# A change to a kernel

A Trainium2 kernel in Tile for eight cores. Each change is traced through the code before it is run; then its result is given, and at the end why.

## The inputs

From the reference program:

~~~python
kernel_name = 'mk_metaformer_d1_conv_nchw256_r4_0c400a'
_drawn_inputs = setup_float32
def setup_float32(seed: int=0):
    np.random.seed(seed)
    _w = jnp.asarray
    def _rec_inputs():
        import jax
        import jax.numpy as jnp
        _gk = jax.random.key(0)
        x = -0.0003957 + 1 * jax.random.normal(jax.random.fold_in(_gk, 1), (16, 64, 56, 56), jnp.float32)
        return x
    x = _rec_inputs()
    def _L0_conv_setup():
        import jax, jax.numpy as jnp
        import numpy as np
        B, C, H, W = (16, 64, 56, 56)
        K = 7
        G = 16
        RR = 4
        CR = C // RR
        EPS = 1e-05
        key = jax.random.key(0)
        ks = jax.random.split(key, 7)
        s1 = 1.0 / np.sqrt(C)
        s2 = 1.0 / np.sqrt(CR)
        return {'x': jax.random.normal(ks[0], (B, C, H, W), jnp.float32), 'w1': jax.random.uniform(ks[1], (CR, C), jnp.float32, -s1, s1), 'b1': jax.random.uniform(ks[2], (CR,), jnp.float32, -s1, s1), 'gamma': jnp.ones((CR,), jnp.float32), 'beta': jnp.zeros((CR,), jnp.float32), 'w2': jax.random.uniform(ks[3], (K * K * G, CR), jnp.float32, -s2, s2), 'b2': jax.random.uniform(ks[4], (K * K * G,), jnp.float32, -s2, s2)}
    _L0_conv_all = _L0_conv_setup()
    _L0_conv_in = {k: v for k, v in _L0_conv_all.items() if k in ('w1', 'b1', 'gamma', 'beta', 'w2', 'b2')}
    del _L0_conv_all
    def _L0_ffn_setup():
        import jax, jax.numpy as jnp
        import numpy as np
        TOP_K = 2
        key = jax.random.key(0)
        ks = jax.random.split(key, 4)
        B, L, D, H, E = (8, 1024, 64, 256, 8)
        s = 0.02
        return {'x': jax.random.normal(ks[0], (B, L, D), jnp.float32), 'Wg': jax.random.normal(ks[1], (D, E), jnp.float32) * s, 'bg': jnp.zeros((E,), jnp.float32), 'W1': jax.random.normal(ks[2], (E, D, H), jnp.float32) * s, 'b1': jnp.zeros((E, H), jnp.float32), 'W2': jax.random.normal(ks[3], (E, H, D), jnp.float32) * s, 'b2': jnp.zeros((E, D), jnp.float32)}
    _L0_ffn_all = _L0_ffn_setup()
    _L0_ffn_in = {k: v for k, v in _L0_ffn_all.items() if k in ('Wg', 'bg', 'W1', 'b1', 'W2', 'b2')}
    del _L0_ffn_all
    return {'x': x, 'L0_conv_w1': _L0_conv_in['w1'], 'L0_conv_b1': _L0_conv_in['b1'], 'L0_conv_gamma': _L0_conv_in['gamma'], 'L0_conv_beta': _L0_conv_in['beta'], 'L0_conv_w2': _L0_conv_in['w2'], 'L0_conv_b2': _L0_conv_in['b2'], 'L0_ffn_Wg': _L0_ffn_in['Wg'], 'L0_ffn_bg': _L0_ffn_in['bg'], 'L0_ffn_W1': _L0_ffn_in['W1'], 'L0_ffn_b1': _L0_ffn_in['b1'], 'L0_ffn_W2': _L0_ffn_in['W2'], 'L0_ffn_b2': _L0_ffn_in['b2']}
def setup_float32(seed=0):
    import zlib
    import numpy as np
    out = dict(_drawn_inputs(seed))
    spreads = {'L0_conv_gamma': (1.0, 0.2),
     'L0_conv_beta': (0.0, 0.1),
     'L0_ffn_bg': (0.0, 0.496),
     'L0_ffn_b1': (0.0, 0.8),
     'L0_ffn_b2': (0.0, 0.368)}
    factors = {'L0_conv_b1': 8.0, 'L0_ffn_Wg': 2.804, 'L0_ffn_W1': 8.0, 'L0_ffn_W2': 7.475}
    for name, (base, spread) in spreads.items():
        noise = np.random.default_rng([zlib.crc32(name.encode()), seed]).standard_normal(out[name].shape)
        drawn = base * np.exp(spread * noise) if base else spread * noise
        out[name] = jnp.asarray(drawn.astype(out[name].dtype))
    for name, factor in factors.items():
        out[name] = (out[name] * factor).astype(out[name].dtype)
    return out
def setup_inputs():
    return {k: jnp.asarray(v).astype(jnp.bfloat16) for k, v in setup_float32(0).items()}
~~~

## The kernel

This version passes the check below.

~~~python
import numpy as np
import concourse.bass as bass
import concourse.tile as tile
from concourse import mybir
BF = mybir.dt.bfloat16
F32 = mybir.dt.float32
HF = mybir.dt.float16
ACT = mybir.ActivationFunctionType
ALU = mybir.AluOpType
AX = mybir.AxisListType
H = W = 56
PX = H * W
NB = 7
TS = 448
STEPS = (4, 8, 8, 8, 8, 8, 8, 4)
NS = len(STEPS)
H0 = [sum(STEPS[:s]) for s in range(NS)]
KK = 17
M7 = 7 * KK
WP = 62
ROW = WP * 128
def input_shard_spec():
    return {"x": (("core_a", "core_b", "hbm"), None, None, None)}
def _consts():
    c = np.zeros((128, 128 + 128 + 64 + 7 + 7 * 91 + 2 * M7 + 16), np.float32)
    o = 0
    blk = np.eye(64) - 1.0 / 64
    c[0:64, 0:64] = blk
    c[64:128, 64:128] = blk
    o = 128
    c[:, o : o + 128] = np.eye(128)
    o = 256
    c[0:64, o : o + 64] = np.eye(64)
    c[64:128, o : o + 64] = np.eye(64)
    o = 320
    for w in range(7):
        c[w * KK : (w + 1) * KK, o + w] = 1.0
    o = 327
    for w in range(7):
        for i in range(7):
            for j in range(7):
                c[i * 7 + j, o + w * 91 + i * 13 + w + j] = 1.0
    o = 327 + 637
    for w in range(7):
        for k in range(KK):
            c[k, o + w * KK + k] = 1.0
    o = 327 + 637 + M7
    for p in range(112):
        h2, wc = divmod(p, 56)
        c[p, o + wc % 7 * KK : o + wc % 7 * KK + KK] = 1.0
        c[p, o + M7 + h2 * 8 + wc // 7] = 1.0
    sel = np.zeros((128, M7), np.float32)
    for w in range(7):
        for v in range(7):
            for k in range(KK):
                sel[w * KK + k, v * KK + k] = 1.0 / 56.0
    return c.astype(np.float16), sel
def kernel(tc: tile.TileContext, ins: dict, outs: list) -> None:
    nc = tc.nc
    x = ins["x"]
    out = outs[0]
    groups = [list(range(8))]
    cnp, selnp = _consts()
    cdram = nc.inline_tensor(cnp, name="k_consts")
    sdram = nc.inline_tensor(selnp, name="k_sel")
    zdram = nc.inline_tensor(np.zeros(8192, np.float16), name="k_zero")
    with (
        tc.tile_pool(name="const", bufs=1) as cp,
        tc.tile_pool(name="big", bufs=1) as bp,
        tc.tile_pool(name="work", bufs=2) as wp,
        tc.tile_pool(name="psum", bufs=1, space=bass.MemoryType.PSUM) as pp,
        tc.tile_pool(name="dram", bufs=1, space=bass.MemoryType.DRAM) as dp,
    ):
        with tc.manual_schedule(engines={mybir.EngineType.PE, mybir.EngineType.Activation, mybir.EngineType.DVE, mybir.EngineType.Pool, mybir.EngineType.SP}):
            V, S, G, P = nc.vector, nc.scalar, nc.gpsimd, nc.tensor
            x_sb = bp.tile([128, PX], BF, name="x_sb")
            xf = x[:, :, :, :].rearrange("i c h w -> (i c) (h w)")
            cst = cp.tile([128, cnp.shape[1]], HF, name="cst")
            S.dma_start(out=cst[:, 0:256], in_=cdram[:, 0:256])
            n = PX // 4
            for q in range(4):
                nc.sync.dma_start(out=x_sb[:, q * n : (q + 1) * n], in_=xf[:, q * n : (q + 1) * n])
            w1t = cp.tile([16, 64], BF, name="w1t")
            S.dma_start(out=w1t[:], in_=ins["L0_conv_w1"][:, :])
            eps_ln = cp.tile([128, 1], F32, name="eps_ln")
            V.memset(eps_ln[:], 1e-6)
            eps_bn = cp.tile([128, 1], F32, name="eps_bn")
            V.memset(eps_bn[:], 1e-5)
            warm = cp.tile([128, 1], F32, name="warm")
            S.activation(warm[:], eps_bn[:], ACT.Sqrt)
            w1m = cp.tile([16, 1], F32, name="w1m")
            w1c = cp.tile([16, 128], HF, name="w1c")
            zt = cp.tile([128, 384], HF, name="zt")
            V.memset(zt[:], 0.0)
            s_w2 = cp.tile([49, 16, KK], BF, name="s_w2")
            sel_f = cp.tile([128, M7], F32, name="sel_f")
            cen = cst[:, 0:128]
            idn = cst[:, 128:256]
            ii = cst[:, 256:320]
            sel7 = cst[:, 320:327]
            selw = cst[0:112, 327 + 637 + M7 : 327 + 637 + 2 * M7]
            msk16 = cst[0:112, 327 + 637 + 2 * M7 : 327 + 637 + 2 * M7 + 16]
            mhalf = cp.tile([128, 8], F32, name="mhalf")
            G.memset(mhalf[:], -0.5)
            wgh = cp.tile([128, 16], HF, name="wgh")
            wglo = cp.tile([128, 16], HF, name="wglo")
            G.memset(wgh[:], 0.0)
            G.memset(wglo[:], 0.0)
            b2bd = cp.tile([16, 128], BF, name="b2bd")
            G.memset(b2bd[:], 0.0)
            w1s = cp.tile([128, 2048], HF, name="w1s")
            w1p = cp.tile([128, 7 * 136], HF, name="w1p")
            V.memset(w1p[:], 0.0)
            tw = cp.tile([128, 16, 128], HF, name="tw")
            V.memset(tw[:], 0.0)
            gb = cp.tile([KK, 2], BF, name="gb")
            V.memset(gb[:, 0:1], 0.0)
            V.memset(gb[:, 1:2], 1.0)
            st = cp.tile([128, 2], F32, name="st")
            V.memset(st[:], 0.0)
            tnt = [cp.tile([128, 4, 2, 64], HF, name=f"tnt{v}") for v in range(2)]
            for v in range(2):
                V.memset(tnt[v][:, :, :, 63:64], 1.0)
            V.tensor_reduce(out=w1m[:], in_=w1t[:], axis=AX.X, op=ALU.add)
            V.tensor_scalar(out=w1m[:], in0=w1m[:], scalar1=1.0 / 64, scalar2=None, op0=ALU.mult)
            V.tensor_tensor(
                out=w1c[:].rearrange("k (i c) -> k i c", i=2), in0=w1t[:].unsqueeze(1).broadcast_to([16, 2, 64]),
                in1=w1m[:].unsqueeze(2).broadcast_to([16, 2, 64]), op=ALU.subtract,
            )
            imt = [bp.tile([128, 8 * 8 * 128], HF, name=f"im{v}") for v in range(2)]
            G.dma_start(out=s_w2[:, :, 0:16], in_=ins["L0_conv_w2"][:, :].rearrange("(t g) k -> t g k", g=16))
            G.dma_start(out=s_w2[:, :, 16:17], in_=ins["L0_conv_b2"][:].rearrange("(t g k) -> t g k", g=16, k=1))
            G.dma_start(out=cst[:, 256:], in_=cdram[:, 256:])
            w1l = cp.tile([128, 2048], BF, name="w1l")
            w1r = cp.tile([128, 2048], BF, name="w1r")
            fw1 = ins["L0_ffn_W1"]
            for i in range(2):
                G.dma_start(
                    out=w1l[64 * i : 64 * i + 64, :].rearrange("c (e h) -> c e h", e=8),
                    in_=fw1[:, :, :].rearrange("e c h -> c e h"),
                )
            last = fw1[:, 63, :]
            G.dma_start(
                out=w1r[:].rearrange("c (e h) -> c e h", e=8),
                in_=bass.AP(last.tensor, last.offset, [[0, 128], [64 * 256, 8], [1, 256]]),
            )
            img_t = dp.tile([WP, WP, 128], HF, name="img_t")
            for a in (0, 59):
                G.dma_start(
                    out=img_t[a : a + 3, :, :].rearrange("w h c -> (w h c)").rearrange("(p f) -> p f", p=128),
                    in_=zt[:, 0:186],
                )
                G.dma_start(out=img_t[3:59, a : a + 3, :].rearrange("w h c -> w (h c)"), in_=zt[0:56, :])
            G.dma_start(out=gb[0:16, 0:1], in_=ins["L0_conv_gamma"][:].rearrange("(k o) -> k o", o=1))
            G.dma_start(out=gb[0:16, 1:2], in_=ins["L0_conv_beta"][:].rearrange("(k o) -> k o", o=1))
            G.dma_start(out=sel_f[:], in_=sdram[:, :])
            wgl = cp.tile([128, 2, 8], BF, name="wgl")
            wgd = cp.tile([128, 8], F32, name="wgd")
            w2s = cp.tile([128, 16, 64], BF, name="w2s")
            G.tensor_tensor(out=w1s[:], in0=w1l[:], in1=w1r[:], op=ALU.subtract)
            xnt = bp.tile([112, 28, 128], HF, name="xnt")
            ss = wp.tile([112, 56], F32, name="ssx", bufs=1)
            sd = wp.tile([112, 56], F32, name="sdx", bufs=1)
            rs = wp.tile([112, 56], F32, name="rsx", bufs=1)
            def center(b, t):
                for j in range(4):
                    q = 4 * b + j
                    P.matmul(t[:112, j * 128 : (j + 1) * 128], x_sb[:, q * 112 : (q + 1) * 112], cen, start=True, stop=True)
                return t[:112, :]
            def hpair():
                t = pp.tile([128, 2, 512], F32, name="cx", tag="h", bufs=2)
                return [t[:, 0, :], t[:, 1, :]]
            def rstd(f):
                S.activation(sd[:, f], ss[:, f], ACT.Sqrt, bias=eps_ln[:112, :], scale=1.0 / 64)
                V.reciprocal(rs[:, f], sd[:, f])
            def normalize(b, t):
                V.tensor_tensor(
                    out=xnt[:, 4 * b : 4 * b + 4, :].rearrange("p j (i c) -> p (j i) c", i=2),
                    in0=t.rearrange("p (g c) -> p g c", c=64),
                    in1=rs[:, 8 * b : 8 * b + 8].unsqueeze(2).broadcast_to([112, 8, 64]),
                    op=ALU.mult,
                )
            def put_img(b0, b1, eng=nc.sync):
                for h2 in range(2):
                    eng.dma_start(
                        out=img_t[3:59, 3 + 8 * b0 + h2 : 3 + 8 * b1 + h2 - 1 : 2, :],
                        in_=xnt[56 * h2 : 56 * h2 + 56, 4 * b0 : 4 * b1, :],
                    )
            def load_im(s, engines=(nc.sync,)):
                rb, h0 = STEPS[s], H0[s]
                im = imt[s % 2]
                for wb in range(8):
                    src = img_t[7 * wb : 7 * wb + 13, h0 : h0 + rb + 6, :]
                    engines[wb % len(engines)].dma_start(
                        out=im[0:91, wb * rb * 128 : (wb + 1) * rb * 128],
                        in_=bass.AP(src.tensor, src.offset, [[128, 7], [ROW, 13], [1, rb * 128]]),
                    )
            for b0, nb, tag in ((0, 2, "h"), (2, 2, "h"), (4, 1, "y"), (5, 1, "y"), (6, 1, "w")):
                if nb == 2:
                    t = pp.tile([128, 2, 512], F32, name="cx", tag="h", bufs=2)
                else:
                    t = pp.tile([128, 1, 512], F32, name="cx1", tag=tag, bufs=2 if tag == "y" else 1)
                for v in range(nb):
                    center(b0 + v, t[:, v, :])
                sq = wp.tile([112, 2, 512], F32, name="sq", bufs=2)
                S.activation(sq[:, 0:nb, :], t[:112, 0:nb, :], ACT.Square)
                V.tensor_reduce(
                    out=ss[:, 8 * b0 : 8 * (b0 + nb)], in_=sq[:, 0:nb, :].rearrange("p b (g c) -> p (b g) c", c=64),
                    axis=AX.X, op=ALU.add,
                )
                if b0 == 0:
                    psw = pp.tile([128, 512], F32, name="psw", tag="m", bufs=1)
                    P.matmul(psw[:, 0:16], w1c[:], idn[0:16, 0:16], start=True, stop=True)
                    V.tensor_copy(
                        w1p[:].rearrange("p (w f) -> p w f", f=136)[:, :, 0:16],
                        psw[:, 0:16].unsqueeze(1).broadcast_to([128, 7, 16]),
                    )
                if b0 == 2:
                    rstd(slice(0, 16))
                    c2 = hpair()
                    t0 = center(0, c2[0])
                    t1 = center(1, c2[1])
                    normalize(0, t0)
                    put_img(0, 1)
            normalize(1, t1)
            put_img(1, 2)
            rstd(slice(16, 56))
            raw = [pp.tile([128, 512], F32, name=f"raw{i}", tag="y", bufs=2) for i in range(2)]
            for w in range(7):
                for i in range(2):
                    P.matmul(
                        raw[i][:M7, 0:TS], w1p[64 * i : 64 * i + 64, w * M7 : (w + 1) * M7],
                        x_sb[64 * i : 64 * i + 64, w : w + 447 * 7 + 1 : 7], start=w == 0, stop=w == 6,
                    )
            load_im(0)
            rexp, rrep, rr, rawsb = [], [], [], []
            for i in range(2):
                a = wp.tile([112, 28, 16], HF, name="rexp")
                V.tensor_tensor(
                    out=a[:], in0=rs[:, i:56:2].unsqueeze(2).broadcast_to([112, 28, 16]),
                    in1=msk16.unsqueeze(1).broadcast_to([112, 28, 16]), op=ALU.mult,
                )
                rexp.append(a)
            for i in range(2):
                a = cp.tile([128, TS], F32, name=f"rawsb{i}")
                S.copy(a[:M7, :], raw[i][:M7, 0:TS])
                rawsb.append(a)
                t = pp.tile([128, 512], F32, name="rrep", tag=("w", "m")[i], bufs=1)
                P.matmul(t[:M7, 0:TS], selw, rexp[i][:].rearrange("p q f -> p (q f)"), start=True, stop=True)
                rrep.append(t)
            for w in range(7):
                ps = pp.tile([128, 512], F32, name="ps_tw", tag="y", bufs=2)
                P.matmul(
                    ps[:91, 0 : 16 * KK], cst[0:49, 327 + w * 91 : 327 + (w + 1) * 91],
                    s_w2[:].rearrange("t g k -> t (g k)"), start=True, stop=True,
                )
                S.copy(tw[0:91, :, w * KK : (w + 1) * KK], ps[:91, 0 : 16 * KK].rearrange("p (g k) -> p g k", g=16))
            bns = cp.tile([128, 2, 6], F32, name="bns")
            for i in range(2):
                V.tensor_tensor(out=rawsb[i][:M7, :], in0=rawsb[i][:M7, :], in1=rrep[i][:M7, 0:TS], op=ALU.mult)
                V.bn_stats(bns[:M7, i, :], rawsb[i][:M7, :])
            mv = cp.tile([128, 2], F32, name="mv")
            V.bn_aggr(mv[:M7, :], bns[:M7, :, :])
            V.tensor_copy(st[:M7, 0:1], mv[:M7, 0:1])
            V.scalar_tensor_tensor(
                out=st[:M7, 1:2], in0=mv[:M7, 0:1], scalar=mv[:M7, 0:1], in1=mv[:M7, 1:2], op0=ALU.mult, op1=ALU.add
            )
            stall = cp.tile([128, 8, 2], F32, name="stall")
            with tc.collective(replica_groups=groups, shared_outs=[stall[:]], sems=1) as cc:
                (recv,) = cc.sems
                inc = cc.remote_dma_broadcast_einops(stall[:], st[:], remote_sem=recv, repeat="R p f -> S p R f")
                cc.wait_inc(recv, inc, acquire=[stall[:]])
            psg = pp.tile([128, 512], F32, name="ps_gb", tag="y", bufs=2)
            P.matmul(psg[:M7, 0:2], cst[0:KK, 327 + 637 : 327 + 637 + M7], gb[:], start=True, stop=True)
            gbr = cp.tile([128, 2], F32, name="gbr")
            V.tensor_copy(gbr[:M7, :], psg[:M7, 0:2])
            load_im(1, (nc.gpsimd, nc.sync))
            c2 = hpair()
            for b in (2, 3):
                normalize(b, center(b, c2[b % 2]))
            wg = ins["L0_ffn_Wg"]
            for i in range(2):
                G.dma_start(out=wgl[64 * i : 64 * i + 64, 0, :], in_=wg[:, :])
            wgrow = wg[63, :]
            G.dma_start(out=wgl[:, 1, :], in_=bass.AP(wgrow.tensor, wgrow.offset, [[0, 128], [1, 8]]))
            for i in range(2):
                G.dma_start(
                    out=w1s[64 * i + 63 : 64 * i + 64, :],
                    in_=ins["L0_ffn_b1"][:, :].rearrange("(o e) h -> o (e h)", o=1),
                )
            for i in range(2):
                G.dma_start(out=b2bd[8 * i : 8 * i + 8, 64 * i : 64 * i + 64], in_=ins["L0_ffn_b2"][:, :])
            for v in range(2):
                z = zdram[0:1]
                G.dma_start(out=imt[v][91:128, :], in_=bass.AP(z.tensor, z.offset, [[0, 37], [1, 8192]]))
            G.dma_start(out=w2s[:], in_=ins["L0_ffn_W2"][:, :, :].rearrange("e (a p) c -> p (e a) c", a=2))
            G.tensor_tensor(out=wgd[:], in0=wgl[:, 0, :], in1=wgl[:, 1, :], op=ALU.subtract)
            for i in range(2):
                p = slice(64 * i, 64 * i + 64)
                f = slice(8 * i, 8 * i + 8)
                G.tensor_copy(wgh[p, f], wgd[p, :])
                G.tensor_tensor(out=wglo[p, f], in0=wgd[p, :], in1=wgh[p, f], op=ALU.subtract)
            for i in range(2):
                G.dma_start(
                    out=wgh[64 * i + 63 : 64 * i + 64, 8 * i : 8 * i + 8],
                    in_=ins["L0_ffn_bg"][:].rearrange("(o e) -> o e", o=1),
                )
            psn = pp.tile([128, 512], F32, name="ps_st", tag="m", bufs=1)
            P.matmul(psn[:M7, 0:16], sel_f[:M7, :], stall[:M7].rearrange("p r f -> p (r f)"), start=True, stop=True)
            bnp = cp.tile([128, 8], F32, name="bnp")
            nv, sdb, rsd, sca, nms, shf = (bnp[:M7, j : j + 1] for j in range(6))
            tot = bnp[:M7, 6:8]
            V.tensor_reduce(out=tot, in_=psn[:M7, 0:16].rearrange("p (r f) -> p f r", f=2), axis=AX.X, op=ALU.add)
            V.scalar_tensor_tensor(out=nv, in0=tot[:, 0:1], scalar=tot[:, 0:1], in1=tot[:, 1:2], op0=ALU.mult, op1=ALU.subtract)
            V.tensor_scalar(out=nv, in0=nv, scalar1=0.0, scalar2=None, op0=ALU.min)
            S.activation(sdb, nv, ACT.Sqrt, bias=eps_bn[:M7, :], scale=-1.0)
            c2 = hpair()
            normalize(4, center(4, c2[0]))
            put_img(2, 5, S)
            V.reciprocal(rsd, sdb)
            V.tensor_tensor(out=sca, in0=gbr[:M7, 0:1], in1=rsd, op=ALU.mult)
            V.tensor_tensor(out=nms, in0=tot[:, 0:1], in1=sca, op=ALU.mult)
            V.tensor_tensor(out=shf, in0=gbr[:M7, 1:2], in1=nms, op=ALU.subtract)
            r_sb = bp.tile([128, 2, TS], F32, name="r_sb")
            for s0 in (0, 1, NS - 1):
                rb = STEPS[s0]
                n = NS - 2 if s0 == 1 else 1
                for i in range(2):
                    f = slice(8 * H0[s0], 8 * (H0[s0] + n * rb))
                    S.activation(
                        r_sb[:M7, i, f].rearrange("p (s w h) -> p s w h", w=8, h=rb),
                        rawsb[i][:M7, f].rearrange("p (s h w) -> p s w h", w=8, h=rb),
                        ACT.Relu, bias=shf, scale=sca,
                    )
            normalize(5, center(5, c2[1]))
            normalize(6, center(6, hpair()[0]))
            put_img(5, 7)
            S.activation(warm[:], eps_bn[:], ACT.Gelu)
            prods, x2s, tns, wts, wbcs, gtss, hss = {}, {}, {}, {}, {}, {}, {}
            def conv(s, j):
                rb = STEPS[s]
                if j == 0:
                    prods[s] = wp.tile([M7, 64, 128], HF, name="prod", bufs=2)
                nc_ = 64 // rb
                i, cb = divmod(j, rb)
                imv = imt[s % 2][:, 0 : 8 * rb * 128].rearrange("p (a c) -> p a c", c=128)
                rv = r_sb[:M7, i, 8 * H0[s] : 8 * (H0[s] + rb)]
                if s < 2:
                    if j % 2 == 1:
                        return
                    y = pp.tile([128, 2, 512], F32, name="yy", tag="h", bufs=2)
                    nb, kr = 2, 91
                else:
                    y = pp.tile([128, 1, 512], F32, name="y", tag="y", bufs=2)
                    nb, kr = 1, 128
                for v in range(nb):
                    yv = y[:, v, :].rearrange("p (a c) -> p a c", c=nc_)
                    for gi in range(nc_ // 4):
                        c0 = nc_ * (cb + v) + 4 * gi
                        P.matmul(
                            yv[:, :, 4 * gi : 4 * gi + 4], tw[0:kr, c0 // 4, :],
                            imv[0:kr, :, 64 * i + c0 : 64 * i + c0 + 4],
                            start=True, stop=True,
                        )
                c0 = 64 * i + nc_ * cb
                ov = prods[s][:, 0 : 8 * rb, c0 : c0 + nb * nc_].rearrange("p a (v c) -> p v a c", v=nb)
                in0 = y[:M7, :, :].rearrange("p v (a c) -> p v a c", c=nc_)
                in1 = rv.unsqueeze(1).unsqueeze(3).broadcast_to([M7, nb, 8 * rb, nc_])
                if (s, j) in ((1, 4), (1, 10)):
                    yt = wp.tile([M7, 2, 512], HF, name="yt", bufs=1)
                    S.copy(yt[:], y[:M7, :, :])
                    in0 = yt[:].rearrange("p v (a c) -> p v a c", c=nc_)
                    G.tensor_tensor(out=ov, in0=in0, in1=in1, op=ALU.mult)
                else:
                    V.tensor_tensor(out=ov, in0=in0, in1=in1, op=ALU.mult)
            chunks = {8: (0, 128, 256, 320), 4: (0, 96)}
            ln = {}
            def combine(s, part):
                rb = STEPS[s]
                if part == 0:
                    ln["px2"] = pp.tile([128, 512], F32, name="px2", tag="m", bufs=1)
                    P.matmul(ln["px2"][:, 0 : W * rb], idn, x_sb[:, W * H0[s] : W * (H0[s] + rb)], start=True, stop=False)
                px2 = ln["px2"]
                for wb in range(4 * part, 4 * part + 4):
                    for h in range(rb):
                        P.matmul(
                            px2[:, h * W + wb * 7 : h * W + wb * 7 + 7], prods[s][:, wb * rb + h, :], sel7[:M7, :],
                            start=False, stop=wb == 7 and h == rb - 1,
                        )
            def x2_copy(s):
                n = W * STEPS[s]
                x2s[s] = wp.tile([128, TS], HF, name="x2", bufs=3)
                S.copy(x2s[s][:, 0:n], ln["px2"][:, 0:n])
            def ln_center(s):
                pc = ln["pc"] = pp.tile([128, 512], F32, name="pc", tag="m", bufs=1)
                for j, o in enumerate(chunks[STEPS[s]]):
                    P.matmul(pc[:, j * 128 : (j + 1) * 128], x2s[s][:, o : o + 128], cen, start=True, stop=True)
            def ln_square(s):
                sq = ln["sq"] = wp.tile([128, 512], F32, name="sq2", bufs=1)
                n = 64 * STEPS[s]
                S.activation(sq[:, 0:n], ln["pc"][:, 0:n], ACT.Square)
            def ln_stats(s):
                ss = wp.tile([128, 8], F32, name="ss")
                n = STEPS[s]
                V.tensor_reduce(
                    out=ss[:, 0:n], in_=ln["sq"][:, 0 : 64 * n].rearrange("p (g c) -> p g c", c=64), axis=AX.X, op=ALU.add
                )
                ve = wp.tile([128, 8], F32, name="ve")
                V.tensor_scalar(out=ve[:, 0:n], in0=ss[:, 0:n], scalar1=1.0 / 64, scalar2=1e-5, op0=ALU.mult, op1=ALU.add)
                ln["rs"] = wp.tile([128, 8], F32, name="rs")
                G.tensor_tensor(out=ln["rs"][:, 0:n], in0=ve[:, 0:n], in1=mhalf[:, 0:n], op=ALU.pow)
            def ln_apply(s):
                tt = tnt[s % 2]
                n = STEPS[s]
                V.tensor_tensor(
                    out=tt[:].rearrange("p j i c -> p (j i) c")[:, 0:n, 0:63],
                    in0=ln["pc"][:].rearrange("p (g c) -> p g c", c=64)[:, 0:n, 0:63],
                    in1=ln["rs"][:, 0:n].unsqueeze(2).broadcast_to([128, n, 63]),
                    op=ALU.mult,
                )
            def ln_back(s):
                tt = tnt[s % 2]
                ptn = ln["ptn"] = pp.tile([128, 512], F32, name="ptn", tag="m", bufs=1)
                for j, o in enumerate(chunks[STEPS[s]]):
                    P.matmul(
                        ptn[:, o : o + 128], tt[:, j, :, :].rearrange("p i c -> p (i c)"), idn,
                        start=True, stop=True,
                    )
            def tn_copy(s):
                tns[s] = wp.tile([128, TS], HF, name="tn", bufs=2)
                n = W * STEPS[s]
                S.copy(tns[s][:, 0:n], ln["ptn"][:, 0:n])
            def gates_mm(s):
                pg = ln["pg"] = pp.tile([128, 512], F32, name="pg", tag="w", bufs=1)
                for j, o in enumerate(chunks[STEPS[s]]):
                    for v, wt in enumerate((wgh, wglo)):
                        P.matmul(
                            pg[:, j * 16 : (j + 1) * 16], tns[s][:, o : o + 128], wt[:],
                            start=v == 0, stop=v == 1,
                        )
            def gtile(s, name, dt=F32, e=8):
                return wp.tile([128, 8, e], dt, name=name)[:, 0 : STEPS[s], :]
            def gates_k(s):
                n = STEPS[s]
                g = ln["g"] = gtile(s, "g")
                V.tensor_copy(g, ln["pg"][:, 0 : 8 * n].rearrange("p (g e) -> p g e", e=8))
            def gates_a(s):
                n = STEPS[s]
                g = ln["g"]
                m1 = ln["m1"] = gtile(s, "m1", e=1)
                V.tensor_reduce(out=m1.rearrange("p g o -> p (g o)"), in_=g, axis=AX.X, op=ALU.max)
                msk = ln["msk"] = gtile(s, "msk")
                V.tensor_tensor(out=msk, in0=g, in1=m1.broadcast_to([128, n, 8]), op=ALU.is_equal)
            def gates_b(s):
                n = STEPS[s]
                g = ln["g"]
                g2 = gtile(s, "g2")
                V.scalar_tensor_tensor(out=g2, in0=ln["msk"], scalar=-1e30, in1=g, op0=ALU.mult, op1=ALU.add)
                m2 = ln["m2"] = gtile(s, "m2", e=1)
                V.tensor_reduce(out=m2.rearrange("p g o -> p (g o)"), in_=g2, axis=AX.X, op=ALU.max)
                sl = ln["sl"] = gtile(s, "sl")
                V.tensor_tensor(out=sl, in0=g, in1=m2.broadcast_to([128, n, 8]), op=ALU.is_ge)
                dm = ln["dm"] = gtile(s, "dm", e=1)
                G.tensor_tensor(out=dm, in0=ln["m1"], in1=m2, op=ALU.subtract)
            def gates_c(s):
                n = STEPS[s]
                th = gtile(s, "th", e=1)
                S.activation(th, ln["dm"], ACT.Tanh, scale=0.5)
                lo = gtile(s, "lo", e=1)
                G.tensor_scalar(out=lo, in0=th, scalar1=-0.5, scalar2=0.5, op0=ALU.mult, op1=ALU.add)
                msk, sl = ln["msk"], ln["sl"]
                G.tensor_tensor(out=msk, in0=msk, in1=th.broadcast_to([128, n, 8]), op=ALU.mult)
                G.tensor_tensor(out=sl, in0=sl, in1=lo.broadcast_to([128, n, 8]), op=ALU.mult)
                wd = ln["wd"] = gtile(s, "wd", HF)
                G.tensor_tensor(out=wd, in0=sl, in1=msk, op=ALU.add)
            def gates_t(s):
                pw = ln["pw"] = pp.tile([128, 512], F32, name="pw", tag="w", bufs=1)
                for j, o in enumerate(chunks[STEPS[s]]):
                    P.matmul(
                        pw[:16, o : o + 128], ln["wd"][:, 2 * j : 2 * j + 2, :].rearrange("p i e -> p (i e)"),
                        idn, start=True, stop=True,
                    )
            def gates_w(s):
                n = W * STEPS[s]
                wt = wts[s] = wp.tile([16, TS], HF, name="wt", bufs=3)
                S.copy(wt[:, 0:n], ln["pw"][:16, 0:n])
                wdr = dp.tile([16, n], HF, name=f"wdr{s}")
                nc.sync.dma_start(out=wdr[:], in_=wt[:, 0:n])
                wbc = wbcs[s] = wp.tile([128, 4, 2, TS], HF, name="wbc", bufs=2)
                for i in range(2):
                    for par in range(2):
                        base = wdr[8 * i + par : 8 * i + par + 7, :]
                        nc.sync.dma_start(
                            out=wbc[64 * par : 64 * par + 64, :, i, 0:n],
                            in_=bass.AP(base.tensor, base.offset, [[0, 64], [2 * n, 4], [1, n]]),
                        )
            def up_mm(s, j):
                n = W * STEPS[s]
                m = TS // n
                ph = pp.tile([128, 2, 512], F32, name="ph", tag="h", bufs=2)
                for u in range(m):
                    c0 = (j * m + u) * 128
                    for i in range(2):
                        P.matmul(
                            ph[:, i, u * n : u * n + n], w1s[64 * i : 64 * i + 64, c0 : c0 + 128],
                            tns[s][64 * i : 64 * i + 64, 0:n], start=True, stop=True,
                        )
                hss[s, j] = ph
            def gelu(s, j):
                n = W * STEPS[s]
                m = TS // n
                hh = wp.tile([128, 2, TS], HF, name="hh", bufs=15)
                S.activation(hh[:], hss[s, j][:, :, 0:TS], ACT.Gelu)
                for u in range(m):
                    hss[s, j * m + u, "h"] = hh[:, :, u * n : u * n + n]
            def down(s, p, i):
                n = W * STEPS[s]
                if i == 0:
                    gtss[s, p] = wp.tile([128, 2, TS], HF, name="gt", bufs=6)
                elif n < TS:
                    return
                py = pp.tile([128, 512], F32, name="py", tag="y", bufs=2) if s >= NS - 3 else pp.tile([128, 512], F32, name="py", tag="w", bufs=1)
                ims_ = (i,) if n == TS else (0, 1)
                for v, im in enumerate(ims_):
                    for ch in range(2):
                        for par in range(2):
                            P.matmul(
                                py[64 * par : 64 * par + 64, v * n : v * n + n], w2s[:, (2 * p + par) * 2 + ch, :],
                                hss[s, 4 * p + 2 * par + ch, "h"][:, im, :], start=ch == 0, stop=ch == 1,
                            )
                V.tensor_tensor(
                    out=gtss[s, p][:, ims_[0] : ims_[-1] + 1, 0:n],
                    in0=py[:, 0:TS].rearrange("p (v n) -> p v n", n=n),
                    in1=wbcs[s][:, p, ims_[0] : ims_[-1] + 1, 0:n], op=ALU.mult,
                )
            def pair_sum(s, q):
                n = W * STEPS[s]
                a, b = gtss[s, 2 * q], gtss[s, 2 * q + 1]
                G.tensor_tensor(out=b[:, :, 0:n], in0=a[:, :, 0:n], in1=b[:, :, 0:n], op=ALU.add)
            evs = {}
            def acc(s):
                n = W * STEPS[s]
                pa = ln["pa"] = pp.tile([128, 512], F32, name="pa", tag="m", bufs=1)
                P.matmul(pa[:, 0:n], idn, x2s[s][:, 0:n], start=True, stop=False)
                P.matmul(pa[:, 0:n], b2bd[:], wts[s][:, 0:n], start=False, stop=False)
                for p in (1, 3) if s < NS - 2 else range(4):
                    for i in range(2):
                        P.matmul(pa[64 * i : 64 * i + 64, 0:n], ii, gtss[s, p][:, i, 0:n], start=False, stop=p == 3)
            def emit(s):
                n = W * STEPS[s]
                ot = wp.tile([128, TS], BF, name="ot", bufs=2)[:, 0:n]
                S.copy(ot, ln["pa"][:, 0:n])
                evt = wp.tile([128, 8 * TS], BF, name="ev", bufs=2)
                ev = evs[s] = evt[:, 0 : 8 * n].rearrange("p (r f) -> p r f", f=n)
                with tc.collective(replica_groups=groups, shared_outs=[ev], sems=1) as cc:
                    (recv,) = cc.sems
                    inc = cc.remote_dma_broadcast_einops(ev, ot, remote_sem=recv, repeat="R p f -> S p R f")
                    cc.wait_inc(recv, inc, acquire=[ev])
            def store(s):
                nc.sync.dma_start(
                    out=out[:, :, H0[s] : H0[s] + STEPS[s], :].rearrange("(r i) c h w -> (i c) r (h w)", i=2), in_=evs[s]
                )
            ev_at = {}
            def at(g, ph, fn, *args):
                ev_at.setdefault((g, ph), []).append((fn, args))
            C, F, E = [], [], []
            g = 0
            for s in range(NS):
                C.append(g)
                g += STEPS[s]
                E.append(g)
            lnorm = dict(comb=((0, "b"), (1, "b")), x2=(1, "z"), cen=(2, "b"), sq=(2, "m"), st=(2, "z"), ap=(4, "z"), bk=(5, "y"), tn=(6, "m"), gm=(7, "b"), gk=(7, "e"), ga=(7, "e"), gb=(7, "z"), gc=(8, "z"), gt=(9, "a"), gw=(9, "m"))
            lfast = dict(comb=((0, "z"), (0, "z")), x2=(0, "z"), cen=(1, "b"), sq=(1, "m"), st=(1, "z"), ap=(2, "z"), bk=(4, "b"), tn=(4, "m"), gm=(5, "b"), gk=(5, "e"), ga=(5, "z"), gb=(5, "z"), gc=(6, "m"), gt=(7, "b"), gw=(7, "m"))
            lsix = dict(lnorm, gt=(10, "a"), gw=(10, "m"))
            chain = dict(x2=x2_copy, cen=ln_center, sq=ln_square, st=ln_stats, ap=ln_apply, bk=ln_back, tn=tn_copy, gm=gates_mm, gk=gates_k, ga=gates_a, gb=gates_b, gc=gates_c, gt=gates_t, gw=gates_w)
            units = {}
            for s in range(NS):
                t, e = (lfast, E[s] + 3) if s == NS - 1 else (lsix if s == NS - 2 else lnorm, E[s])
                for part in range(2):
                    o, ph = t["comb"][part]
                    at(e + o, ph, combine, s, part)
                for k, fn in chain.items():
                    at(e + t[k][0], t[k][1], fn, s)
                f = E[s] + 8 if s < NS - 1 else E[s - 1] + 16
                F.append(f)
                nu = 2 * STEPS[s]
                per = 1 if s == 0 else 2
                for u in range(nu):
                    units.setdefault(f + u // per, []).append((s, u))
                for d in range(8):
                    if s < NS - 2:
                        gd = f + 5 + d
                    elif s == NS - 2:
                        gd = f + 5 + d // 2
                    else:
                        gd = f + 1 + d // 2
                    at(gd, "c", down, s, d // 2, d % 2)
                if s < NS - 2:
                    at(f + 9, "z", pair_sum, s, 0)
                    at(f + 13, "z", pair_sum, s, 1)
                ga = f + 15 if s < NS - 2 else f + 9 if s == NS - 2 else f + 5
                at(ga, "c", acc, s)
                at(ga, "z", emit, s)
                at(ga + 5, "s", store, s)
                for j in range(nu):
                    at(C[s] + j // 2, "k", conv, s, j)
                if s >= 2:
                    at(C[s - 1], "s", load_im, s)
            end = max(g for g, _ in ev_at)
            for g in range(end + 1):
                def run(ph):
                    for fn, args in ev_at.get((g, ph), ()):
                        fn(*args)
                for ph in "sadkbec":
                    run(ph)
                us = units.get(g, [])
                for n, u in enumerate(us):
                    if n == 1:
                        run("m")
                    gelu(*u)
                if len(us) < 2:
                    run("m")
                for u in units.get(g + 1, []):
                    up_mm(*u)
                run("y")
                run("z")
~~~

## The check

Each version is built for the chip and then run in the instruction-level simulator with its race detector on. The run must end, and the outputs must be finite and agree with the reference within bounds. A version can fail by a data race, a semaphore race, a deadlock, NaN or inf, wrong values, a read of memory that it has not written, or a refusal by the build. The simulator fills memory that was never written with NaN and refuses most reads of bytes that still belong to an earlier tile. Tile gives a tile its slot at its first write; tiles of one tag take their slots in the order in which the code first writes them, while other ready work may be reordered; a deadlock over slots is found when the kernel is built.

## Change 1, to the kernel above

~~~diff
--- before.py
+++ after.py
@@ -202,7 +202,7 @@
                     t = pp.tile([128, 1, 512], F32, name="cx1", tag=tag, bufs=2 if tag == "y" else 1)
                 for v in range(nb):
                     center(b0 + v, t[:, v, :])
-                sq = wp.tile([112, 2, 512], F32, name="sq", bufs=2)
+                sq = wp.tile([112, 2, 512], F32, name="sq", bufs=1)
                 S.activation(sq[:, 0:nb, :], t[:112, 0:nb, :], ACT.Square)
                 V.tensor_reduce(
                     out=ss[:, 8 * b0 : 8 * (b0 + nb)], in_=sq[:, 0:nb, :].rearrange("p b (g c) -> p (b g) c", c=64),
@@ -387,10 +387,15 @@
                             px2[:, h * W + wb * 7 : h * W + wb * 7 + 7], prods[s][:, wb * rb + h, :], sel7[:M7, :],
                             start=False, stop=wb == 7 and h == rb - 1,
                         )
+            def evac(s, out, in_):
+                if s >= NS - 2:
+                    V.tensor_copy(out, in_)
+                else:
+                    S.copy(out, in_)
             def x2_copy(s):
                 n = W * STEPS[s]
                 x2s[s] = wp.tile([128, TS], HF, name="x2", bufs=3)
-                S.copy(x2s[s][:, 0:n], ln["px2"][:, 0:n])
+                evac(s, x2s[s][:, 0:n], ln["px2"][:, 0:n])
             def ln_center(s):
                 pc = ln["pc"] = pp.tile([128, 512], F32, name="pc", tag="m", bufs=1)
                 for j, o in enumerate(chunks[STEPS[s]]):
@@ -429,7 +434,7 @@
             def tn_copy(s):
                 tns[s] = wp.tile([128, TS], HF, name="tn", bufs=2)
                 n = W * STEPS[s]
-                S.copy(tns[s][:, 0:n], ln["ptn"][:, 0:n])
+                evac(s, tns[s][:, 0:n], ln["ptn"][:, 0:n])
             def gates_mm(s):
                 pg = ln["pg"] = pp.tile([128, 512], F32, name="pg", tag="w", bufs=1)
                 for j, o in enumerate(chunks[STEPS[s]]):
@@ -483,7 +488,7 @@
             def gates_w(s):
                 n = W * STEPS[s]
                 wt = wts[s] = wp.tile([16, TS], HF, name="wt", bufs=3)
-                S.copy(wt[:, 0:n], ln["pw"][:16, 0:n])
+                evac(s, wt[:, 0:n], ln["pw"][:16, 0:n])
                 wdr = dp.tile([16, n], HF, name=f"wdr{s}")
                 nc.sync.dma_start(out=wdr[:], in_=wt[:, 0:n])
                 wbc = wbcs[s] = wp.tile([128, 4, 2, TS], HF, name="wbc", bufs=2)
@@ -509,7 +514,7 @@
             def gelu(s, j):
                 n = W * STEPS[s]
                 m = TS // n
-                hh = wp.tile([128, 2, TS], HF, name="hh", bufs=15)
+                hh = wp.tile([128, 2, TS], HF, name="hh", bufs=17)
                 S.activation(hh[:], hss[s, j][:, :, 0:TS], ACT.Gelu)
                 for u in range(m):
                     hss[s, j * m + u, "h"] = hh[:, :, u * n : u * n + n]
@@ -549,7 +554,7 @@
             def emit(s):
                 n = W * STEPS[s]
                 ot = wp.tile([128, TS], BF, name="ot", bufs=2)[:, 0:n]
-                S.copy(ot, ln["pa"][:, 0:n])
+                evac(s + 1, ot, ln["pa"][:, 0:n])
                 evt = wp.tile([128, 8 * TS], BF, name="ev", bufs=2)
                 ev = evs[s] = evt[:, 0 : 8 * n].rearrange("p (r f) -> p r f", f=n)
                 with tc.collective(replica_groups=groups, shared_outs=[ev], sems=1) as cc:
@@ -569,19 +574,19 @@
                 C.append(g)
                 g += STEPS[s]
                 E.append(g)
-            lnorm = dict(comb=((0, "b"), (1, "b")), x2=(1, "z"), cen=(2, "b"), sq=(2, "m"), st=(2, "z"), ap=(4, "z"), bk=(5, "y"), tn=(6, "m"), gm=(7, "b"), gk=(7, "e"), ga=(7, "e"), gb=(7, "z"), gc=(8, "z"), gt=(9, "a"), gw=(9, "m"))
+            lnorm = dict(comb=((0, "b"), (1, "b")), x2=(1, "z"), cen=(2, "b"), sq=(2, "z"), st=(2, "z"), ap=(3, "z"), bk=(4, "y"), tn=(5, "m"), gm=(6, "b"), gk=(6, "e"), ga=(6, "e"), gb=(6, "z"), gc=(7, "m"), gt=(8, "a"), gw=(8, "m"))
             lfast = dict(comb=((0, "z"), (0, "z")), x2=(0, "z"), cen=(1, "b"), sq=(1, "m"), st=(1, "z"), ap=(2, "z"), bk=(4, "b"), tn=(4, "m"), gm=(5, "b"), gk=(5, "e"), ga=(5, "z"), gb=(5, "z"), gc=(6, "m"), gt=(7, "b"), gw=(7, "m"))
-            lsix = dict(lnorm, gt=(10, "a"), gw=(10, "m"))
+            lsix = dict(lnorm, gt=(9, "a"), gw=(9, "m"))
             chain = dict(x2=x2_copy, cen=ln_center, sq=ln_square, st=ln_stats, ap=ln_apply, bk=ln_back, tn=tn_copy, gm=gates_mm, gk=gates_k, ga=gates_a, gb=gates_b, gc=gates_c, gt=gates_t, gw=gates_w)
             units = {}
             for s in range(NS):
-                t, e = (lfast, E[s] + 3) if s == NS - 1 else (lsix if s == NS - 2 else lnorm, E[s])
+                t, e = (lfast, E[s] + 1) if s == NS - 1 else (lsix if s == NS - 2 else lnorm, E[s])
                 for part in range(2):
                     o, ph = t["comb"][part]
                     at(e + o, ph, combine, s, part)
                 for k, fn in chain.items():
                     at(e + t[k][0], t[k][1], fn, s)
-                f = E[s] + 8 if s < NS - 1 else E[s - 1] + 16
+                f = E[s] + 6 if s < NS - 1 else E[s - 1] + 14
                 F.append(f)
                 nu = 2 * STEPS[s]
                 per = 1 if s == 0 else 2
@@ -589,16 +594,16 @@
                     units.setdefault(f + u // per, []).append((s, u))
                 for d in range(8):
                     if s < NS - 2:
-                        gd = f + 5 + d
+                        gd = f + 6 + d
                     elif s == NS - 2:
-                        gd = f + 5 + d // 2
+                        gd = f + 6 + d // 2
                     else:
                         gd = f + 1 + d // 2
                     at(gd, "c", down, s, d // 2, d % 2)
                 if s < NS - 2:
-                    at(f + 9, "z", pair_sum, s, 0)
+                    at(f + 10, "z", pair_sum, s, 0)
                     at(f + 13, "z", pair_sum, s, 1)
-                ga = f + 15 if s < NS - 2 else f + 9 if s == NS - 2 else f + 5
+                ga = f + 20 if s == NS - 4 else f + 16 if s < NS - 2 else f + 10 if s == NS - 2 else f + 5
                 at(ga, "c", acc, s)
                 at(ga, "z", emit, s)
                 at(ga + 5, "s", store, s)
~~~

### Trace

1. The diff, in order:
 - Prologue `sq`: `bufs` 2 to 1 (tag `sq`, SBUF).
 - New `evac(s, out, in_)`: DVE copy for s >= 6, ACT copy otherwise.
 - `x2_copy`, `tn_copy`, `gates_w`: go through `evac` (sources are PSUM tags `m`, `m`, `w`).
 - `hh`: `bufs` 15 to 17.
 - `emit`: uses `evac(s + 1, ...)`, so DVE from s = 5.
 - `lnorm` and `lsix`: most chain events move one group earlier; `sq` goes to "z", `gc` to "m".
 - Last step: `e = E[s] + 1`, was `E[s] + 3`.
 - `f`: `E[s] + 6` (was 8); last step `E[s - 1] + 14` (was 16).
 - `gd`: f+6 for s <= 6; first `pair_sum` at f+10.
 - `ga`: f+20 for s == 4, f+16 for the other s < 6, f+10 for s = 6, f+5 for s = 7. Touches tag `m` (`pa`) and the lifetimes of `x2`, `wt`, `gt`, `ev`.

2. Numbers. STEPS is (4,8,8,8,8,8,8,4), so E = 4,12,20,28,36,44,52,56. New f = 10,18,26,34,42,50,58,66. `acc` groups: 26,34,42,50,62,66,68,71. Phase order in a group: s,a,d,k,b,e,c, gelus with m between them, `up_mm` for the next group, y, z.

3. Space and `sq`. `sq` loses one buffer of 2*512*4 = 4096 bytes; `hh` gains two of 2*448*2 = 1792, or 3584. The net is 512 bytes less. With one `sq`, each ACT Square waits for the DVE reduce of the previous one, and that reduce comes earlier in DVE order and needs only that Square. In b0 = 2 the `rstd` needs `ss` of both reduces, already issued. This closes.

4. Engine legality. `evac` reads PSUM and writes SBUF in fp16 or bf16 from DVE. The Trainium skill's PSUM page lets VectorE read PSUM at any dtype, and each copy has one PSUM input. `emit` calls `evac(s + 1, ot, ...)` with s + 1 = 8 at the most, which only enters the comparison. Legal.

5. Does `tn` exist before `up_mm`? `tn` is at E+5 "m"; the first unit of f = E+6 gets its `up_mm` at the end of group E+5, after "m". For s = 7, `tn` is at 61 "m" and `up_mm` at the end of 65. Within E+2 "z", `sq` is listed before `st` by `chain` order. Closed.

6. Tag `h`, two slots. Conv of s = 1 occupies groups 4 to 11, and `up_mm` of s = 0 now starts at the end of group 9. The sequence is yy(9), ph(10), yy(10), ph(11), yy(11), ph(12). ph(11) needs ph(10) read by the gelu of group 10, emitted before it; yy(11) needs yy(10) read by the DVE product at 10 "k". Each predecessor's reader is already issued. No cycle.

7. Tag `m`, one slot. In a steady period px2 runs from E "b" to E+1 "z", pc from E+2 "b" to E+3 "z", ptn from E+4 "y" to E+5 "m", and `pa` sits in groups 26, 34, 42, 50, that is E+6 of a later step. At the tail: ptn(6) from 56 to 57 "m", px2(7) at 57 "z", pc(7) 58 to 59, ptn(7) at 61, pa(4) at 62, then 66, 68, 71. The intervals are disjoint; at 58, the place f+16 would give, pa(4) would have met pc(7). That accounts for f+20.

8. Tag `w`, one slot. pw(5) is written at 52 "a" and copied by ACT at 52 "m", while down(4) writes `py` at 52 "c". Does PE wait for an ACT instruction that waits for PE? ACT has only the first gelu of 52 before the copy; that gelu needs `up_mm` from group 51 and an `hh` slot freed at f+7 = 49, against 52. No cycle. For s = 6 the copy is on DVE at 61 "m", and down(5) uses tag `y`, so PE is not held.

9. `hh` with 17 slots. At group f+k the tiles 2k and 2k+1 need 2k-17 and 2k-16 released. Downs release 0..3 at f+7, 4..7 at f+9, 8..11 at f+11, 12..15 at f+13. k = 8 needs 0 (f+7); k = 10 needs 4 (f+9); k = 15 needs 14 (f+13). For s = 7, group 66 needs tile 0 of s = 6 (64) and group 69 needs 6 (65). Closed.

10. `gt` with 6 slots. Tile p = 3 of s = 5 is first written at 62 "c", and p = 1 of s = 4 is read by acc(4) at 62 "c"; `acc` of s = 4 was appended before `down` of s = 5, so it precedes. s = 7 p = 2 at 69 needs s = 6 p = 0, released by acc(6) at 68. Closed. `ev` with two: emit(6) at 68 needs store(4) at 67; emit(7) at 71 "z" needs store(5) at 71 "s". Closed.

11. `x2` with `bufs=3`, unchanged in the diff. x2(s) is written at E+1 "z" and last read by `P.matmul(pa[:, 0:n], idn, x2s[s][:, 0:n], ...)` in acc(s). x2(3) at 29 needs acc(0) at 26: fine. x2(5) at 45 needs acc(2) at 42: fine. x2(6) at 53 needs acc(3) at 50: fine. x2(7) uses `lfast` with e = 57, so it is written at 57 "z" and needs the slot of x2(4), released only by acc(4) at group 62 "c".
 Before the change, acc(4) was at 44+15 = 59 "c" and x2(7) at 59 "z", in the right order. Now the release comes five groups later than the write.

12. Does that close into a cycle? `x2_copy(7)` is a DVE `V.tensor_copy` into the new x2 tile; it waits for the PE matmul of acc(4). On PE, `ln_center(7)` stands at 58 "b": `P.matmul(pc[...], x2s[s][:, o : o + 128], cen, ...)` with s = 7, which needs that copy. acc(4) stands behind it on PE at 62. All five engines are under `tc.manual_schedule`, so acc(4) is taken in written order behind `ln_center(7)`. DVE waits for PE at 62, PE at 58 waits for DVE. Tile cannot give x2(7) another slot: the three are held by x2(4), x2(5), x2(6), whose accs are at 62, 66, 68.

13. `wt`, three slots as well: wt(7) at 64 "m" needs acc(4) at 62. That one is in order, so `x2` alone is broken.

14. Weighing: space, PSUM tags, `hh`, `gt`, `ev` and operand rules close. The `x2` ring does not, and the cycle depends on no timing, so a slot deadlock, found when the kernel is built, is the expected first failure.

Verdict before the run: it deadlocks (chance of passing: 3 in 100).

### Result

The version deadlocked.

~~~text
concourse.bass_interp.DeadlockException: Deadlock detected!
Tile x2_2602 (needed by I-2603, InstTensorCopy from kernel.py::392) is waiting for a slot of tag 'x2' (without tag= or offset=, a tile's tag is its name) of pool 'work' (bufs=3); all of that tag's slots are held by x2_1741, x2_2097, x2_2453.
If the tiles on a line above must be live at the same time, raise bufs= for their tag or give some of them another tag.
Core 0, ins I-2614, InstMatmult from kernel.py::402 deadlocked waiting for instruction I-2603, InstTensorCopy from kernel.py::392 to complete in instruction I-2614
Core 0, ins I-2615, InstMatmult from kernel.py::402 deadlocked waiting for instruction I-2603, InstTensorCopy from kernel.py::392 to complete in instruction I-2615
Core 0, ins I-2615, InstMatmult from kernel.py::402 deadlocked waiting for instruction I-2614, InstMatmult from kernel.py::402 to start in instruction I-2615
Core 0, ins I-2617, InstTensorCopy from kernel.py::451 deadlocked waiting for instruction I-2603, InstTensorCopy from kernel.py::392 to start in instruction I-2617
Core 0, ins I-2619, InstTensorReduce from kernel.py::456 deadlocked waiting for instruction I-2617, InstTensorCopy from kernel.py::451 to complete in instruction I-2619
Core 0, ins I-2621, InstTensorTensor from kernel.py::458 deadlocked waiting for instruction I-2619, InstTensorReduce from kernel.py::456 to complete in instruction I-2621
Core 0, ins I-2621, InstTensorTensor from kernel.py::458 deadlocked waiting for instruction I-2617, InstTensorCopy from kernel.py::451 to complete in instruction I-2621
Core 0, ins I-2624, InstMatmult from kernel.py::532 deadlocked waiting for instruction I-2615, InstMatmult from kernel.py::402 to start in instruction I-2624
Core 0, ins I-2625, InstMatmult from kernel.py::532 deadlocked waiting for instruction I-2624, InstMatmult from kernel.py::532 to start in instruction I-2625
Core 0, ins I-2626, InstMatmult from kernel.py::532 deadlocked waiting for 
~~~

## Trying a fix

Steps 11 and 12 found this fault. I-2603 is the DVE copy for x2(7); x2_1741, x2_2097 and x2_2453 are x2(4), x2(5) and x2(6); I-2614 and I-2615 are the `ln_center(7)` matmuls. The later `acc(4)` needs a fourth x2 slot; moving it would disturb tag `m`.

~~~diff
--- before.py
+++ after.py
@@ -395,5 +395,5 @@
             def x2_copy(s):
                 n = W * STEPS[s]
-                x2s[s] = wp.tile([128, TS], HF, name="x2", bufs=3)
+                x2s[s] = wp.tile([128, TS], HF, name="x2", bufs=4)
                 evac(s, x2s[s][:, 0:n], ln["px2"][:, 0:n])
             def ln_center(s):
~~~

With four slots x2(7), at 57, reuses x2(3), whose last read is acc(3) at 50, and x2(6) reuses x2(2), read last at 42. The slot costs 896 bytes a partition, 384 more than the passing kernel; a recount gives about 207,200 bytes against about 212,800. The other rings, wbc and tn included, close in written order. A second fault hidden at the tail or in a collective is the remaining risk. Chance of passing: 88 in 100.

The patched version passed the check.

The run confirms that one more x2 slot cures the deadlock, and that no second fault of the check lay behind it, in the tail, the collectives or the other rings. The space fits; the byte total itself is not confirmed, and the patched version was not run on a chip. The patch adds no order and takes back no line of the change; it costs 896 bytes a partition.

## Why change 1 failed

The rule, whose first half the message states and whose second follows from the order in the code: a tile of a tag with all slots held waits for a release, and that release must not wait, by data or by its engine's order, for the new write or for anything that waits for it. Before the change three slots were enough because `acc(4)`, at 59 "c", stood ahead of `ln_center(7)`, at 60 "b", on PE.

On a chip. The build stops while the instructions are being ordered, so no program exists and nothing reaches a chip.

The trace in hindsight. Steps 11 and 12 decided it and hold. A side sentence in step 3 is false. Step 3 says that in b0 = 2 the `rstd` needs `ss` of both reduces; `rstd(slice(0, 16))` reads `ss[:, 0:16]`, which the reduce of b0 = 0 alone writes (8*0 to 8*2), while the reduce of b0 = 2 writes 16 to 32. Its conclusion, that one `sq` closes, stands. Step 7 holds on a recount: at f+16 = 58 "c" `pa` would meet `pc`, held from 58 "b" to 59 "z", and 26, 34, 42, 50 are E+6 of steps 2 to 5. Step 13 is borne out: the patched version keeps `wt` at three slots and passes. The failing build stopped at `x2`, so tags `h`, `w`, `hh`, `gt` and `ev` were settled only by the patched version.

To carry over. When a change moves a tile's last reader later or a later step's first write of the same tag earlier, list write and release places per slot for every step, the irregular last ones included, and check that no release waits, by data or by its engine's order, for the new write or for anything that waits for it.
